# Order of pair transposes and final-layer steps in the last block, with a new home for the late output rows

A Trainium2 kernel in raw Bass, reviewed for correctness before it was run.

## The reference

~~~python
import numpy as np
import jax
import jax.numpy as jnp
def _softmax(x, axis=-1):
    return jax.nn.softmax(x, axis=axis)
def _gelu(x):
    return jax.nn.gelu(x, approximate=True)
def _silu(x):
    return jax.nn.silu(x)
def _sigmoid(x):
    return jax.nn.sigmoid(x)
def _layernorm(x, axis=-1, eps=1e-05):
    m = jnp.mean(x, axis=axis, keepdims=True)
    v = jnp.var(x, axis=axis, keepdims=True)
    return (x - m) / jnp.sqrt(v + eps)
def _scatter_add(tgt, idx, src, axis=0):
    return tgt.at[idx].add(src)
def _segment_sum(src, seg, n):
    return jax.ops.segment_sum(src, seg, n)
kernel_name = 'mk_dlrm_tower_d1_rec_r8_6635b7'
def setup_inputs(seed: int=0):
    np.random.seed(seed)
    _w = jnp.asarray
    def _rec_inputs():
        import jax
        import jax.numpy as jnp
        _tk = jax.random.key(seed)
        ids = jnp.stack([jax.random.randint(jax.random.fold_in(_tk, 200 + f), (2048,), 0, v, jnp.int32) for f, v in enumerate([125000, 1000, 12500, 12500, 12500, 1000, 12500, 1250, 1000, 12500, 1250, 1250, 1000, 1000, 1000, 1250, 12500, 12500, 12500, 1250, 1250, 1000, 1250, 1250, 1000, 1000])], axis=1)
        tbl_0 = 0.05 * jax.random.normal(jax.random.fold_in(_tk, 500 + 0), (125000, 128), jnp.float32)
        tbl_1 = 0.05 * jax.random.normal(jax.random.fold_in(_tk, 500 + 1), (1000, 128), jnp.float32)
        tbl_2 = 0.05 * jax.random.normal(jax.random.fold_in(_tk, 500 + 2), (12500, 128), jnp.float32)
        tbl_3 = 0.05 * jax.random.normal(jax.random.fold_in(_tk, 500 + 3), (12500, 128), jnp.float32)
        tbl_4 = 0.05 * jax.random.normal(jax.random.fold_in(_tk, 500 + 4), (12500, 128), jnp.float32)
        tbl_5 = 0.05 * jax.random.normal(jax.random.fold_in(_tk, 500 + 5), (1000, 128), jnp.float32)
        tbl_6 = 0.05 * jax.random.normal(jax.random.fold_in(_tk, 500 + 6), (12500, 128), jnp.float32)
        tbl_7 = 0.05 * jax.random.normal(jax.random.fold_in(_tk, 500 + 7), (1250, 128), jnp.float32)
        tbl_8 = 0.05 * jax.random.normal(jax.random.fold_in(_tk, 500 + 8), (1000, 128), jnp.float32)
        tbl_9 = 0.05 * jax.random.normal(jax.random.fold_in(_tk, 500 + 9), (12500, 128), jnp.float32)
        tbl_10 = 0.05 * jax.random.normal(jax.random.fold_in(_tk, 500 + 10), (1250, 128), jnp.float32)
        tbl_11 = 0.05 * jax.random.normal(jax.random.fold_in(_tk, 500 + 11), (1250, 128), jnp.float32)
        tbl_12 = 0.05 * jax.random.normal(jax.random.fold_in(_tk, 500 + 12), (1000, 128), jnp.float32)
        tbl_13 = 0.05 * jax.random.normal(jax.random.fold_in(_tk, 500 + 13), (1000, 128), jnp.float32)
        tbl_14 = 0.05 * jax.random.normal(jax.random.fold_in(_tk, 500 + 14), (1000, 128), jnp.float32)
        tbl_15 = 0.05 * jax.random.normal(jax.random.fold_in(_tk, 500 + 15), (1250, 128), jnp.float32)
        tbl_16 = 0.05 * jax.random.normal(jax.random.fold_in(_tk, 500 + 16), (12500, 128), jnp.float32)
        tbl_17 = 0.05 * jax.random.normal(jax.random.fold_in(_tk, 500 + 17), (12500, 128), jnp.float32)
        tbl_18 = 0.05 * jax.random.normal(jax.random.fold_in(_tk, 500 + 18), (12500, 128), jnp.float32)
        tbl_19 = 0.05 * jax.random.normal(jax.random.fold_in(_tk, 500 + 19), (1250, 128), jnp.float32)
        tbl_20 = 0.05 * jax.random.normal(jax.random.fold_in(_tk, 500 + 20), (1250, 128), jnp.float32)
        tbl_21 = 0.05 * jax.random.normal(jax.random.fold_in(_tk, 500 + 21), (1000, 128), jnp.float32)
        tbl_22 = 0.05 * jax.random.normal(jax.random.fold_in(_tk, 500 + 22), (1250, 128), jnp.float32)
        tbl_23 = 0.05 * jax.random.normal(jax.random.fold_in(_tk, 500 + 23), (1250, 128), jnp.float32)
        tbl_24 = 0.05 * jax.random.normal(jax.random.fold_in(_tk, 500 + 24), (1000, 128), jnp.float32)
        tbl_25 = 0.05 * jax.random.normal(jax.random.fold_in(_tk, 500 + 25), (1000, 128), jnp.float32)
        _rk = jax.random.fold_in(_tk, 7)
        r_dense_x = -0.000514642 + 1.00011 * jax.random.normal(jax.random.fold_in(_rk, 101), (2048, 128), jnp.float32)
        W_top1 = 0.0456912 * jax.random.normal(jax.random.fold_in(_tk, 801), (479, 512), jnp.float32)
        W_top2 = 0.0441942 * jax.random.normal(jax.random.fold_in(_tk, 802), (512, 256), jnp.float32)
        W_top3 = 0.0625 * jax.random.normal(jax.random.fold_in(_tk, 803), (256, 1), jnp.float32)
        b_top1 = jnp.zeros((512,), jnp.float32)
        b_top2 = jnp.zeros((256,), jnp.float32)
        return (r_dense_x, ids, tbl_0, tbl_1, tbl_2, tbl_3, tbl_4, tbl_5, tbl_6, tbl_7, tbl_8, tbl_9, tbl_10, tbl_11, tbl_12, tbl_13, tbl_14, tbl_15, tbl_16, tbl_17, tbl_18, tbl_19, tbl_20, tbl_21, tbl_22, tbl_23, tbl_24, tbl_25, W_top1, b_top1, W_top2, b_top2, W_top3)
    r_dense_x, ids, tbl_0, tbl_1, tbl_2, tbl_3, tbl_4, tbl_5, tbl_6, tbl_7, tbl_8, tbl_9, tbl_10, tbl_11, tbl_12, tbl_13, tbl_14, tbl_15, tbl_16, tbl_17, tbl_18, tbl_19, tbl_20, tbl_21, tbl_22, tbl_23, tbl_24, tbl_25, W_top1, b_top1, W_top2, b_top2, W_top3 = _rec_inputs()
    def _L0_rec_setup():
        import jax, jax.numpy as jnp
        import numpy as np
        F = 26
        D = 128
        B = 2048
        _TRIU_I, _TRIU_J = np.triu_indices(F + 1, k=1)
        _TRIU_I = jnp.asarray(_TRIU_I)
        _TRIU_J = jnp.asarray(_TRIU_J)
        key = jax.random.key(seed)
        k1, k2 = jax.random.split(key)
        sparse_x = jax.random.normal(k1, (B, F, D), dtype=jnp.float32)
        dense_x = jax.random.normal(k2, (B, D), dtype=jnp.float32)
        return {'sparse_x': sparse_x, 'dense_x': dense_x}
    _L0_rec_all = _L0_rec_setup()
    _L0_rec_in = {k: v for k, v in _L0_rec_all.items() if k in ()}
    del _L0_rec_all
    return {'r_dense_x': r_dense_x, 'ids': ids, 'tbl_0': tbl_0, 'tbl_1': tbl_1, 'tbl_2': tbl_2, 'tbl_3': tbl_3, 'tbl_4': tbl_4, 'tbl_5': tbl_5, 'tbl_6': tbl_6, 'tbl_7': tbl_7, 'tbl_8': tbl_8, 'tbl_9': tbl_9, 'tbl_10': tbl_10, 'tbl_11': tbl_11, 'tbl_12': tbl_12, 'tbl_13': tbl_13, 'tbl_14': tbl_14, 'tbl_15': tbl_15, 'tbl_16': tbl_16, 'tbl_17': tbl_17, 'tbl_18': tbl_18, 'tbl_19': tbl_19, 'tbl_20': tbl_20, 'tbl_21': tbl_21, 'tbl_22': tbl_22, 'tbl_23': tbl_23, 'tbl_24': tbl_24, 'tbl_25': tbl_25, 'W_top1': W_top1, 'b_top1': b_top1, 'W_top2': W_top2, 'b_top2': b_top2, 'W_top3': W_top3}
def reference(r_dense_x, ids, tbl_0, tbl_1, tbl_2, tbl_3, tbl_4, tbl_5, tbl_6, tbl_7, tbl_8, tbl_9, tbl_10, tbl_11, tbl_12, tbl_13, tbl_14, tbl_15, tbl_16, tbl_17, tbl_18, tbl_19, tbl_20, tbl_21, tbl_22, tbl_23, tbl_24, tbl_25, W_top1, b_top1, W_top2, b_top2, W_top3):
    import jax
    import jax.numpy as jnp
    def _L0_rec_ref(sparse_x, dense_x):
        import jax, jax.numpy as jnp
        import numpy as np
        F = 26
        D = 128
        B = 2048
        _TRIU_I, _TRIU_J = np.triu_indices(F + 1, k=1)
        _TRIU_I = jnp.asarray(_TRIU_I)
        _TRIU_J = jnp.asarray(_TRIU_J)
        combined = jnp.concatenate([sparse_x, dense_x[:, None, :]], axis=1)
        interact = jnp.einsum('bfd,bgd->bfg', combined, combined)
        return interact[:, _TRIU_I, _TRIU_J]
    e = jnp.stack([tbl_0[ids[:, 0]], tbl_1[ids[:, 1]], tbl_2[ids[:, 2]], tbl_3[ids[:, 3]], tbl_4[ids[:, 4]], tbl_5[ids[:, 5]], tbl_6[ids[:, 6]], tbl_7[ids[:, 7]], tbl_8[ids[:, 8]], tbl_9[ids[:, 9]], tbl_10[ids[:, 10]], tbl_11[ids[:, 11]], tbl_12[ids[:, 12]], tbl_13[ids[:, 13]], tbl_14[ids[:, 14]], tbl_15[ids[:, 15]], tbl_16[ids[:, 16]], tbl_17[ids[:, 17]], tbl_18[ids[:, 18]], tbl_19[ids[:, 19]], tbl_20[ids[:, 20]], tbl_21[ids[:, 21]], tbl_22[ids[:, 22]], tbl_23[ids[:, 23]], tbl_24[ids[:, 24]], tbl_25[ids[:, 25]]], axis=1)
    z = _L0_rec_ref(e, r_dense_x)
    z = z.reshape(z.shape[0], -1)
    h = jnp.concatenate([z, r_dense_x], axis=1)
    h = jnp.maximum(h @ W_top1 + b_top1, 0.0)
    h = jnp.maximum(h @ W_top2 + b_top2, 0.0)
    y = h @ W_top3
    return y
_drawn_inputs = setup_inputs
def setup_inputs(seed=0):
    import zlib
    import numpy as np
    out = dict(_drawn_inputs(seed))
    spreads = {'b_top1': (0.0, 0.1), 'b_top2': (0.0, 0.1)}
    factors = {}
    for name, (base, spread) in spreads.items():
        noise = np.random.default_rng([zlib.crc32(name.encode()), seed]).standard_normal(out[name].shape)
        drawn = base * np.exp(spread * noise) if base else spread * noise
        out[name] = jnp.asarray(drawn.astype(out[name].dtype))
    for name, factor in factors.items():
        out[name] = (out[name] * factor).astype(out[name].dtype)
    return out
~~~

## The kernel before

This version passed the check below.

~~~python
from contextlib import ExitStack
import numpy as np
import concourse.bass as bass
from concourse import mybir
P = 128
B = 2048
D = 128
NF = 27
DENSE = 26
QUAD = 32
SPG = P // QUAD
GROUPS = P // SPG
TILES = B // P
BT = 4
NB = TILES // BT
SB = BT * P
ONEHOT = [1, 5, 8, 12, 13, 14, 21, 24, 25]
GATHERED = [f for f in range(26) if f not in ONEHOT]
NG = len(GATHERED)
NO = len(ONEHOT)
OH_ROWS = 1000
OH_K = 8
OH_P = OH_ROWS // OH_K
OH_SPLIT = 112
TCH = 4
TF = (NG + TCH - 1) // TCH
GC = 4
CG = GROUPS // GC
GS = 2
IDB = 3
IR, IW = 3, 172
NS = 4
NX = 0
NA = NO - NX
ND = 1 + NO - NS
COLUMN_OF = GATHERED + ONEHOT[NA:] + ONEHOT[NO - NS:NA] + [DENSE] + ONEHOT[:NO - NS]
NPAIR = NF * (NF - 1) // 2
HALF = (NF - 1) // 2
TOP = NF - HALF
PITCH = NF + HALF
ZK = 3
ZP = NPAIR // ZK
H1, H2 = 512, 256
M1, M2 = H1 // P, H2 // P
F32 = mybir.dt.float32
F32R = mybir.dt.float32r
I32 = mybir.dt.int32
ALU = mybir.AluOpType
ACT = mybir.ActivationFunctionType
JOBS = [(b, 0, SB) for b in range(NB - 1)] + [(NB - 1, 0, 2 * P), (NB - 1, 2 * P, 3 * P)]
TAIL_JOB = (NB - 1, SB - P, SB)
def pair_order():
    return [(g, (g + k) % NF) for g in range(NF) for k in range(1, HALF + 1)]
def top1_row_order():
    first = {}
    for i in range(NF):
        for j in range(i + 1, NF):
            first[(i, j)] = len(first)
    rows = []
    for a, b in pair_order():
        i, j = sorted((COLUMN_OF[a], COLUMN_OF[b]))
        rows.append(first[(i, j)])
    return rows + list(range(NPAIR, NPAIR + D))
def tile_steps(t):
    b, u = divmod(t, BT)
    last = b == NB - 1
    T = [("T", t, c) for c in range(TF)]
    G = [("G", t, c) for c in range(GC)]
    Z = [("Z", t - 1)]
    PL = [("P", t + 1)] if t + 1 < TILES else []
    O = [("O", b + 1, m) for m in range(NO)]
    def L(job):
        return [("L", job, 1, m) for m in range(M1)] + [("L", job, 2, m) for m in range(M2)] + [("L", job, 3, 0)]
    def halves(m, h):
        return [("H", b + 1, m, h)]
    J = L(b - 1) if b else []
    N, E = L(NB - 1), L(NB)
    if t == 0:
        A = [("O", 0, m) for m in range(NA)]
        S = [("S", m) for m in range(NA)]
        return (S[0:4] + A[0:1] + S[4:5] + A[1:2] + S[5:6] + T[0:1] + A[2:3] + S[6:7] + T[1:2] + A[3:4] + S[7:8]
                + T[2:3] + A[4:5] + S[8:9] + T[3:4] + A[5:6] + T[4:5] + A[6:9] + [("P", 0)]
                + O[0:1] + G[0:1] + PL + G[1:2] + O[1:2] + G[2:4])
    if t == TILES - 1:
        return T[0:1] + N[6:7] + T[1:2] + Z + E[0:4] + T[2:3] + E[4:6] + T[3:5] + G
    if last and u == 0:
        return T[0:4] + Z + T[4:5] + G[0:1] + PL + G[1:2] + J[0:1] + G[2:4] + J[1:2]
    if last and u == 1:
        return T[0:1] + J[2:3] + T[1:2] + J[3:4] + Z + T[2:5] + G[0:1] + PL + G[1:2] + J[4:5] + G[2:4] + J[5:6]
    if last:
        return T[0:1] + J[6:7] + T[1:2] + Z + T[2:3] + N[0:3] + T[3:5] + N[3:4] + G[0:1] + PL + G[1:2] + N[4:5] + G[2:4] + N[5:6]
    if u == 0:
        return T[0:2] + O[0:1] + T[2:3] + Z + T[3:5] + O[1:2] + J[0:1] + G[0:1] + PL + G[1:2] + J[1:2] + G[2:4]
    if u == 1 and b == 0:
        return T[0:2] + O[2:3] + T[2:3] + Z + T[3:5] + halves(3, 0) + G[0:1] + PL + G[1:2] + halves(3, 1) + G[2:4]
    if u == 1:
        return T[0:2] + J[2:3] + T[2:3] + O[2:3] + T[3:5] + J[3:4] + Z + G[0:1] + PL + G[1:2] + O[3:4] + G[2:4]
    if u == 2 and b == 0:
        return T[0:4] + Z + O[4:5] + T[4:5] + halves(5, 0) + G[0:1] + PL + G[1:2] + halves(5, 1) + G[2:4]
    if u == 2:
        return T[0:2] + J[4:5] + T[2:4] + Z + T[4:5] + O[4:5] + G[0:1] + PL + G[1:2] + O[5:6] + G[2:4]
    if b == 0:
        return T[0:3] + O[6:7] + T[3:4] + Z + O[7:8] + T[4:5] + halves(8, 0) + G[0:2] + halves(8, 1) + G[2:3] + PL + G[3:4]
    return T[0:2] + J[5:6] + T[2:3] + O[6:7] + T[3:4] + Z + T[4:5] + O[7:8] + J[6:7] + G[0:2] + O[8:9] + G[2:3] + PL + G[3:4]
def beside(step):
    return step[0] == "L" and step[1] >= NB - 2 and step[3] % 2 == 1
END = [("L", NB, 3, 0)]
TAIL = [("L", 1, m) for m in range(M1)] + [("L", 2, m) for m in range(M2)] + [("L", 3, 0)]
def bank_uses():
    steps = [s for t in range(TILES) for s in tile_steps(t) if s[0] in "ZL"] + END
    return [s for s in steps if not beside(s)], [s for s in steps if beside(s)]
BACK_INDEX, PROD_INDEX = [{s: i for i, s in enumerate(uses)} for uses in bank_uses()]
def onehots_of(t):
    return [s[:3] for s in tile_steps(t) if (s[0] == "O" and s[1] > 0) or (s[0] == "H" and s[3] == 0)]
def ahead_of(t):
    return (2, 1, 2, 1) if t == 0 else (0, 6, 0, 0) if t + 1 < TILES and onehots_of(t + 1) else (0, 0, 0, 0)
def order_of(b, m):
    return NO * b + m - NX * (b > 0)
NP = NO * NB - NX
def build(nc, dense_t, ids, ids_t, w1, b1, w2, b2, w3, out, tables):
    with ExitStack() as ctx:
        def sb(name, shape, dt=F32):
            return ctx.enter_context(nc.sbuf_tensor(name, shape, dt))
        def psum(name, shape):
            return ctx.enter_context(nc.psum_tensor(name, shape, F32))
        def sem(name):
            return ctx.enter_context(nc.semaphore(name))
        ct = sb("ct", [P, 2, GROUPS, SPG, QUAD])
        gat = sb("gat", [P, GS, NG, D])
        idx = sb("idx", [P, TILES, NG + NX], I32)
        idb = sb("idb", [P, IDB, IR, IW + 1], I32)
        tab_hi = sb("tab_hi", [P, NO, OH_K, D], F32R)
        tab_lo = sb("tab_lo", [P, NO, OH_K, D], F32R)
        ring = sb("ring", [P, OH_K, IR * IW], F32R)
        oh = sb("oh", [P, 2, ND, SB])
        oh_last = sb("oh_last", [P, NS, SB])
        rowid_i = sb("rowid_i", [P, OH_K], I32)
        rowid = sb("rowid", [P, OH_K])
        ident = sb("ident", [P, P])
        z1_flat = sb("z1", [P, GROUPS * NF])
        z1 = z1_flat[:, :].rearrange("p (g f) -> p g f", f=NF)
        zc = z1_flat[:, 0:NPAIR]
        zc_last = gat[:, (TILES - 2) % GS, 0:TCH, :].rearrange("p i d -> p (i d)")[:, 0:NPAIR]
        z2 = sb("z2", [P, NF, PITCH])
        zt = sb("zt", [P, ZK, SB])
        w1z = sb("w1z", [P, ZK, H1])
        w1d = sb("w1d", [P, H1])
        w2s = sb("w2s", [P, M1, H2])
        w3s = sb("w3s", [P, M2])
        b1s = sb("b1s", [P, M1])
        b2s = sb("b2s", [P, M2])
        h1 = sb("h1", [P, M1, SB])
        h2 = sb("h2", [P, M2, SB])
        front = psum("front", [P, 2, TCH, P])
        prod = psum("prod", [P, SB])
        gram = psum("gram", [P, 4, SB])
        back = psum("back", [P, SB])
        tail_banks = [front[:, i, :, :].rearrange("p f s -> p (f s)") for i in range(2)]
        tail_banks += [gram[:, i, :] for i in range(4)]
        tail_banks += [front[:, 0, 1:TCH, :].rearrange("p f s -> p (f s)")]
        ids_in = sem("ids_in")
        id_rows_in = sem("id_rows_in")
        rows_ready = sem("rows_ready")
        spread = sem("spread")
        spread_copied = sem("spread_copied")
        ids_rest_in = sem("ids_rest_in")
        dense_in = [sem(f"dense_in{i}") for i in range(2)]
        gathered = [[sem(f"gathered{i}_{c}") for c in range(TF)] for i in range(GS)]
        idb_in = [sem(f"idb_in{i}") for i in range(IDB)]
        table_in = [sem(f"table_in{m}") for m in range(NO)]
        weights_in = sem("weights_in")
        rowid_made = sem("rowid_made")
        ident_zeroed = sem("ident_zeroed")
        ident_ready = sem("ident_ready")
        rowid_ready = sem("rowid_ready")
        pads_ready = sem("pads_ready")
        hi_ready = sem("hi_ready")
        halves_copied = sem("halves_copied")
        lo_ready = sem("lo_ready")
        transposed = sem("transposed")
        front_free = sem("front_free")
        built = sem("built")
        used = sem("used")
        prod_free = sem("prod_free")
        placed = sem("placed")
        gram_done = sem("gram_done")
        gram_act = sem("gram_act")
        gram_dve = sem("gram_dve")
        z1_turned = sem("z1_turned")
        z2_wrapped = sem("z2_wrapped")
        pairs_ready = sem("pairs_ready")
        low_turned = sem("low_turned")
        low_wrapped = sem("low_wrapped")
        low_picked = sem("low_picked")
        last_turned = sem("last_turned")
        last_zt_act = sem("last_zt_act")
        last_zt_dve = sem("last_zt_dve")
        back_done = sem("back_done")
        back_free = sem("back_free")
        beside_done = sem("beside_done")
        tail_done = sem("tail_done")
        tail_free = sem("tail_free")
        y_ready = sem("y_ready")
        y_out = sem("y_out")
        def fill_columns(t, c):
            part = (c + TF - 1) % TF if t < BT else c
            return range(part * TCH, min((part + 1) * TCH, NG))
        def extra(t, c):
            return NX if t < BT and c == 0 else 0
        def extra_rows(t, e):
            return oh_last[:, e, t * D:(t + 1) * D]
        def gathers_landed(t, c):
            return sum(len(fill_columns(i, c)) + extra(i, c) for i in range(t % GS, t + 1, GS))
        def raw_table(m):
            if m < 2:
                return gat[0:OH_P, GS - 1, m * OH_K:(m + 1) * OH_K, :].rearrange("p i d -> p (i d)")
            if m < 5:
                return oh[0:OH_P, 1, 2 * (m - 2):2 * (m - 1), :].rearrange("p e s -> p (e s)")
            if m < 6:
                return oh_last[0:OH_P, NX:NX + 2, :].rearrange("p e s -> p (e s)")
            if m < 8:
                return h1[0:OH_P, 2 * (m - 6):2 * (m - 5), :].rearrange("p m s -> p (m s)")
            return zt[0:OH_P, 0:2, :].rearrange("p k s -> p (k s)")
        id_rows = idb[0:NA, 0, :, :].rearrange("p r c -> p (r c)")[:, 0:SB]
        id_rows_f = tab_lo[0:NA, NO - 1, 0:BT, :].rearrange("p k s -> p (k s)")
        pick_row = tab_hi[0:NA, NO - 2:NO, :, :].rearrange("p m k d -> p (m k) d")[:, 2 * OH_K - NA:2 * OH_K, :]
        ids_homes = [h2[:, 0, :], h2[:, 1, :], zt[:, 2, :]]
        def spread_ids(m):
            return gram[:, m % 2, :]
        def table_half(h):
            return gram[0:OH_P, 2 + h, :]
        def gram_bank(n):
            return gram[:, n % 4, 0:CG * NF].rearrange("p (i f) -> p i f", f=NF)
        def products_home(b, m):
            return oh[:, b % 2, 1 + m, :] if m < NO - NS else oh_last[:, (m + NX - (NO - NS)) % NS, :]
        yrow = h1[0:1, 0, :]
        def third(k):
            return (back, prod, gram[:, 2, :])[k][0:ZP, 0:P]
        def wrap(copy):
            return copy(z2[:, TOP:NF, NF:PITCH], z2[:, TOP:NF, 0:HALF])
        block = ctx.enter_context(nc.Block())
        @block.sync
        def _(sp):
            def load_idb(n):
                b, m = divmod(n + NX, NO)
                if n >= NA + IDB:
                    sp.wait_ge(built, OH_K * (n - IDB + 1))
                src = ids_t[m:m + 1, b * IR * IW:(b + 1) * IR * IW].rearrange("a (r c) -> a r c", r=IR)
                sp.dma_start(idb[:, n % IDB, :, 0:IW], src.to_broadcast([P, IR, IW])).then_inc(idb_in[n % IDB], 16)
            def load_dense(b):
                sp.dma_start(oh[:, b % 2, 0, :], dense_t[:, b * SB:(b + 1) * SB]).then_inc(dense_in[b % 2], 16)
            def store(job, columns):
                b, lo, hi = columns
                sp.wait_ge(y_ready, job + 1)
                sp.dma_start(out[b * SB + lo:b * SB + hi, :].rearrange("s a -> a s"), yrow[0:1, lo:hi]
                             ).then_inc(y_out, 16)
            sp.dma_start(idx[:, 0, :], ids[:, 0:NG + NX]).then_inc(ids_in, 16)
            sp.dma_start(id_rows, ids_t[0:NA, 0:SB]).then_inc(id_rows_in, 16)
            for m in range(NO):
                src = tables[ONEHOT[m]].rearrange("(p k) d -> p (k d)", k=OH_K)
                for lo, hi in ((0, OH_SPLIT), (OH_SPLIT, OH_P)):
                    sp.dma_start(raw_table(m)[lo:hi, :], src[lo:hi, :]).then_inc(table_in[m], 16)
                if m == 1:
                    sp.dma_start(idx[:, 1:TILES, :], ids[:, NG + NX:].rearrange("p (t f) -> p t f", f=NG + NX)
                                 ).then_inc(ids_rest_in, 16)
            sp.wait_ge(rows_ready, 2)
            for n in range(NA, NA + IDB):
                load_idb(n)
            load_dense(0)
            sp.dma_start(w1z[0:ZP, :, :], w1[0:NPAIR, :].rearrange("(k p) n -> p k n", p=ZP)).then_inc(weights_in, 16)
            sp.dma_start(w1d[:, :], w1[NPAIR:NPAIR + D, :]).then_inc(weights_in, 16)
            sp.dma_start(w2s[:, :, :], w2.rearrange("(k p) n -> p k n", p=P)).then_inc(weights_in, 16)
            with nc.allow_non_contiguous_dma(reason="small vectors, one element per partition"):
                sp.dma_start(w3s[:, :], w3.rearrange("(k p) n -> p (k n)", p=P)).then_inc(weights_in, 16)
                sp.dma_start(b1s[:, :], b1.rearrange("(k p) -> p k", p=P)).then_inc(weights_in, 16)
                sp.dma_start(b2s[:, :], b2.rearrange("(k p) -> p k", p=P)).then_inc(weights_in, 16)
            sp.wait_ge(lo_ready, NO)
            load_dense(1)
            for b in range(NB):
                for m in range(NO):
                    if order_of(b + 1, m) + IDB < NP:
                        load_idb(order_of(b + 1, m) + IDB)
                    if m == 2 and 2 <= b + 1 < NB:
                        sp.wait_ge(back_done, BACK_INDEX[("L", b - 1, 1, M1 - 1)] + 1)
                        sp.wait_ge(gram_done, GC * (BT * b + 2))
                        sp.wait_ge(placed, BT * b)
                        load_dense(b + 1)
                if b > 0:
                    store(b - 1, JOBS[b - 1])
            for job in range(NB - 1, len(JOBS) - 1):
                store(job, JOBS[job])
            store(len(JOBS), (NB - 1, SB - 2 * P, SB))
            sp.wait_ge(y_out, 16 * len(JOBS))
        @block.gpsimd
        def _(pool):
            def gather(t):
                if t == GS - 1:
                    pool.wait_ge(lo_ready, 2)
                    pool.nop(nofuse=True)
                if t >= GS:
                    pool.wait_ge(transposed, TF * (t - GS + 1))
                    pool.nop(nofuse=True)
                for c in range(TF):
                    for i in fill_columns(t, c):
                        nc.gpsimd.indirect_dma_start(
                            out=gat[:, t % GS, i, :], out_offset=None, in_=tables[GATHERED[i]][:, :],
                            in_offset=bass.IndirectOffsetOnAxis(ap=idx[:, t, i:i + 1], axis=0),
                        ).then_inc(gathered[t % GS][c], 16)
                    for e, f in enumerate(ONEHOT[NA:NA + extra(t, c)]):
                        nc.gpsimd.indirect_dma_start(
                            out=extra_rows(t, e), out_offset=None, in_=tables[f][:, :],
                            in_offset=bass.IndirectOffsetOnAxis(ap=idx[:, t, NG + e:NG + e + 1], axis=0),
                        ).then_inc(gathered[t % GS][c], 16)
            nc.gpsimd.iota(rowid_i[:, :], pattern=[[1, OH_K]], base=0, channel_multiplier=OH_K).then_inc(rowid_made, 1)
            nc.gpsimd.memset(ident[:, :], 0.0).then_inc(ident_zeroed, 1)
            pool.wait_ge(ident_zeroed, 1)
            nc.gpsimd.affine_select(out=ident[:, :], in_=ident[:, :], compare_op=ALU.not_equal, fill=1.0, base=0,
                                    pattern=[[-1, P]], channel_multiplier=1).then_inc(ident_ready, 1)
            nc.gpsimd.memset(ct[:, :, :, :, NF:QUAD], 0.0).then_inc(pads_ready, 1)
            pool.wait_ge(ids_in, 16)
            pool.nop(nofuse=True)
            gather(0)
            pool.wait_ge(ids_rest_in, 16)
            pool.nop(nofuse=True)
            for t in range(1, TILES):
                gather(t)
        @block.tensor
        def _(pe):
            def transpose_fill(t, c):
                cols = fill_columns(t, c)
                pe.wait_ge(gathered[t % GS][c], 16 * gathers_landed(t, c))
                if c >= 2:
                    pe.wait_ge(front_free, TF * t + c - 1)
                for n, col in enumerate(cols):
                    ins = nc.tensor.transpose(front[:, (TF * t + c) % 2, n, :], gat[:, t % GS, col, :], ident[:, :])
                for e in range(extra(t, c)):
                    ins = nc.tensor.transpose(front[:, (TF * t + c) % 2, len(cols) + e, :], extra_rows(t, e), ident[:, :])
                ins.then_inc(transposed, 1)
            def onehot_products(b, m, chunks=range(OH_K)):
                n = order_of(b, m)
                if n == 0:
                    pe.wait_ge(hi_ready, 1)
                    for k in range(OH_K):
                        pe.wait_ge(built, k + 1)
                        nc.tensor.matmul(prod[:, :], tab_hi[0:OH_P, m, k, :], ring[0:OH_P, k, 0:SB],
                                         start=(k == 0), stop=False)
                    pe.wait_ge(lo_ready, 1)
                    for k in range(OH_K):
                        nc.tensor.matmul(prod[:, :], tab_lo[0:OH_P, m, k, :], ring[0:OH_P, k, 0:SB],
                                         start=False, stop=(k == OH_K - 1)).then_inc(used, 1)
                    return
                if b == 0 or (b == 1 and m >= NA):
                    pe.wait_ge(lo_ready, m + 1)
                if n > 0 and chunks[0] == 0 and not (b == 1 and m in (3, 4, 6) or b > 1 and m in (1, 2, 3, 4, 6)):
                    pe.wait_ge(prod_free, n)
                for k in chunks:
                    pe.wait_ge(built, OH_K * n + k + 1)
                    nc.tensor.matmul(prod[:, :], tab_hi[0:OH_P, m, k, :], ring[0:OH_P, k, 0:SB],
                                     start=(k == 0), stop=False)
                    nc.tensor.matmul(prod[:, :], tab_lo[0:OH_P, m, k, :], ring[0:OH_P, k, 0:SB],
                                     start=False, stop=(k == OH_K - 1)).then_inc(used, 1)
            def spread_field(m):
                if m == 0:
                    pe.wait_ge(rows_ready, 2)
                if m >= 2:
                    pe.wait_ge(spread_copied, m - 1)
                nc.tensor.matmul(spread_ids(m), pick_row[:, m, :], id_rows_f, start=True, stop=True).then_inc(spread, 1)
            def gram_chunk(t, c):
                n = GC * t + c
                if n == 0:
                    pe.wait_ge(spread_copied, NA)
                    pe.wait_ge(lo_ready, NO)
                if c == 0:
                    pe.wait_ge(front_free, TF * (t + 1))
                    if t == 0:
                        pe.wait_ge(placed, 1)
                        pe.wait_ge(pads_ready, 1)
                for i in range(CG):
                    for j in range(SPG):
                        one = ct[:, t % 2, c * CG + i, j, :]
                        ins = nc.tensor.matmul(gram_bank(n)[QUAD * j:QUAD * (j + 1), i, :], one, one[:, 0:NF],
                                               start=True, stop=True)
                ins.then_inc(gram_done, 1)
            def bank_clear(step):
                if step in PROD_INDEX:
                    pe.wait_ge(prod_free, NP + PROD_INDEX[step])
                elif BACK_INDEX[step] > 0:
                    pe.wait_ge(back_free, BACK_INDEX[step])
            def last_back(job, n):
                return max(BACK_INDEX.get(("L", job, n, m), 0) for m in range((M1, M2)[n - 1]))
            def inputs_ready(job, n):
                if n == 1:
                    b, _, hi = JOBS[job]
                    pe.wait_ge(back_free, BACK_INDEX[("Z", BT * b + hi // P - 1)] + 1)
                    return
                pe.wait_ge(back_free, last_back(job, n - 1) + 1)
                last = ("L", job, n - 1, (M1, M2)[n - 2] - 1)
                if last in PROD_INDEX:
                    pe.wait_ge(prod_free, NP + PROD_INDEX[last] + 1)
            def turn_pairs(t):
                pe.wait_ge(pairs_ready, t + 1)
                if t >= BT and (t + 1) % BT:
                    bank_clear(("Z", t))
                for k in range(ZK):
                    ins = nc.tensor.transpose(back[0:ZP, k * P:(k + 1) * P], zc[:, k * ZP:(k + 1) * ZP], ident[:, :])
                ins.then_inc(back_done, 1)
            def dense_part(bank, columns, m):
                b, lo, hi = columns
                nc.tensor.matmul(bank[:, 0:hi - lo], w1d[:, m * P:(m + 1) * P], oh[:, b % 2, 0, lo:hi], start=True, stop=False)
            def turn_last_pairs():
                pe.wait_ge(pairs_ready, TILES)
                pe.wait_ge(low_picked, 1)
                pe.wait_ge(back_free, BACK_INDEX[END[0]])
                pe.wait_ge(prod_free, NP + len(PROD_INDEX))
                for k in range(ZK):
                    nc.tensor.transpose(third(k), zc_last[:, k * ZP:(k + 1) * ZP], ident[:, :]).then_inc(last_turned, 1)
            def layer_block(bank, columns, n, m):
                b, lo, hi = columns
                units = slice(m * P, (m + 1) * P)
                dst = bank[:, 0:hi - lo]
                if n == 1:
                    if columns != TAIL_JOB:
                        dense_part(bank, columns, m)
                    for k in range(ZK):
                        if columns == TAIL_JOB and m == 0:
                            pe.wait_ge((last_zt_act, last_zt_dve, last_zt_act)[k], (1, 1, 2)[k])
                        ins = nc.tensor.matmul(dst, w1z[0:ZP, k, units], zt[0:ZP, k, lo:hi],
                                               start=False, stop=(k == ZK - 1))
                elif n == 2:
                    for k in range(M1):
                        ins = nc.tensor.matmul(dst, w2s[:, k, units], h1[:, k, lo:hi], start=(k == 0), stop=(k == M1 - 1))
                else:
                    for k in range(M2):
                        for j in range((hi - lo) // P):
                            ins = nc.tensor.matmul(bank[QUAD * j:QUAD * j + 1, 0:P], w3s[:, k:k + 1],
                                                   h2[:, k, lo + j * P:lo + (j + 1) * P],
                                                   start=(k == 0), stop=(k == M2 - 1))
                return ins
            def layer_step(job, n, m):
                if (job, n, m) == (0, 1, 0):
                    pe.wait_ge(weights_in, 16 * 6)
                if m == 0:
                    inputs_ready(job, n)
                if m > 0 or n > 1 and BACK_INDEX[("L", job, n, m)] > last_back(job, n - 1) + 1:
                    bank_clear(("L", job, n, m))
                if beside(("L", job, n, m)):
                    layer_block(prod, JOBS[job], n, m).then_inc(beside_done, 1)
                else:
                    layer_block(back, JOBS[job], n, m).then_inc(back_done, 1)
            pe.wait_ge(ident_ready, 1)
            for t in range(TILES):
                for kind, *q in tile_steps(t):
                    if kind == "T":
                        transpose_fill(*q)
                    elif kind == "S":
                        spread_field(*q)
                    elif kind == "O":
                        onehot_products(*q)
                    elif kind == "H":
                        b, m, h = q
                        onehot_products(b, m, range(h * OH_K // 2, (h + 1) * OH_K // 2))
                    elif kind == "G":
                        gram_chunk(*q)
                    elif kind == "Z":
                        turn_pairs(*q)
                    elif kind == "L":
                        layer_step(*q)
            for m in range(M1):
                if m == 2:
                    pe.wait_ge(gram_act, GC // 2 * (TILES - 1) + 1)
                    pe.wait_ge(gram_dve, GC // 2 * (TILES - 1) + 1)
                dense_part(tail_banks[m], TAIL_JOB, m)
            turn_last_pairs()
            for m in range(M1):
                layer_block(tail_banks[m], TAIL_JOB, 1, m).then_inc(tail_done, 1)
            _, lo, hi = TAIL_JOB
            for k in range(M1):
                pe.wait_ge(tail_free, k + 1)
                for m in range(M2):
                    ins = nc.tensor.matmul(tail_banks[M1 + m][:, 0:P], w2s[:, k, m * P:(m + 1) * P], h1[:, k, lo:hi],
                                           start=(k == 0), stop=(k == M1 - 1))
                    if k == M1 - 1:
                        ins.then_inc(tail_done, 1)
            layer_step(*END[0][1:])
            for k in range(M2):
                pe.wait_ge(tail_free, M1 + k + 1)
                ins = nc.tensor.matmul(tail_banks[M1 + M2][0:1, 0:P], w3s[:, k:k + 1], h2[:, k, lo:hi],
                                       start=(k == 0), stop=(k == M2 - 1))
            ins.then_inc(tail_done, 1)
        @block.scalar
        def _(act):
            def split_high(m):
                act.wait_ge(table_in[m], 32)
                nc.scalar.copy(tab_hi[0:OH_P, m, :, :].rearrange("p k d -> p (k d)"), raw_table(m)).then_inc(hi_ready, 1)
            def copy_halves(m):
                act.wait_ge(table_in[m], 32)
                if m > 0:
                    act.wait_ge(lo_ready, m)
                for h in range(2):
                    nc.scalar.copy(table_half(h), raw_table(m)[:, h * SB:(h + 1) * SB]).then_inc(halves_copied, 1)
            def copy_products(b, m):
                n = order_of(b, m)
                act.wait_ge(used, OH_K * (n + 1))
                if (b, m) == (1, 0):
                    act.wait_ge(lo_ready, 5)
                if b > 0 and m == NO - NS:
                    act.wait_ge(placed, BT * b)
                nc.scalar.copy(products_home(b, m), prod[:, :]).then_inc(prod_free, 1)
            def place_columns(t):
                b, u = divmod(t, BT)
                if u == 0:
                    act.wait_ge(prod_free, order_of(b + 1, 0))
                    act.wait_ge(dense_in[b % 2], 16 * (b // 2 + 1))
                if t >= 2:
                    act.wait_ge(gram_done, GC * (t - 1))
                src = oh[:, b % 2, :, u * P:(u + 1) * P].rearrange("p e (j g) -> p e j g", j=SPG)
                nc.scalar.copy(ct[:, t % 2, :, :, NG + NS:NF].rearrange("p g j e -> p e j g"), src)
                first = NX if b == 0 else 0
                src = oh_last[:, first:NS, u * P:(u + 1) * P].rearrange("p e (j g) -> p e j g", j=SPG)
                nc.scalar.copy(ct[:, t % 2, :, :, NG + first:NG + NS].rearrange("p g j e -> p e j g"), src
                               ).then_inc(placed, 1)
            def copy_fill(t, c):
                act.wait_ge(transposed, TF * t + c + 1)
                cols = fill_columns(t, c)
                n = len(cols) + extra(t, c)
                src = front[:, (TF * t + c) % 2, 0:n, :].rearrange("p f (j g) -> p f j g", j=SPG)
                nc.scalar.copy(ct[:, t % 2, :, :, cols.start:cols.start + n].rearrange("p g j f -> p f j g"), src
                               ).then_inc(front_free, 1)
            def copy_gram(t, c):
                act.wait_ge(gram_done, GC * t + c + 1)
                if c == 0 and t > 0:
                    act.wait_ge(z1_turned, t)
                nc.scalar.copy(z1[:, c * CG:(c + 1) * CG, :], gram_bank(GC * t + c)).then_inc(gram_act, 1)
            def copy_pairs(t):
                u = t % BT
                if t == 0:
                    act.wait_ge(lo_ready, NO)
                act.wait_ge(back_done, BACK_INDEX[("Z", t)] + 1)
                nc.scalar.copy(zt[0:ZP, :, u * P:(u + 1) * P], back[0:ZP, 0:ZK * P].rearrange("p (k s) -> p k s", k=ZK)
                               ).then_inc(back_free, 1)
            def finish_block(bank, columns, job, n, m, free):
                _, lo, hi = columns
                if n < 3:
                    h, bias = ((h1, b1s), (h2, b2s))[n - 1]
                    if (n, m) == (1, 0) and 0 < job < NB:
                        act.wait_ge(y_out, 16 * job)
                    nc.scalar.activation(h[:, m, lo:hi], bank[:, 0:hi - lo], ACT.Relu, bias=bias[:, m:m + 1]
                                         ).then_inc(free, 1)
                else:
                    for j in range((hi - lo) // P):
                        ins = nc.scalar.copy(yrow[0:1, lo + j * P:lo + (j + 1) * P], bank[QUAD * j:QUAD * j + 1, 0:P])
                    ins.then_inc(y_ready, 1)
                    if free is not tail_free:
                        act.wait_ge(y_ready, job + 1)
                        act.nop(nofuse=True).then_inc(free, 1)
            def finish_step(job, n, m):
                if (job, n, m) == (0, 1, 0):
                    act.wait_ge(weights_in, 16 * 6)
                if beside(("L", job, n, m)):
                    act.wait_ge(beside_done, PROD_INDEX[("L", job, n, m)] + 1)
                    finish_block(prod, JOBS[job], job, n, m, prod_free)
                else:
                    act.wait_ge(back_done, BACK_INDEX[("L", job, n, m)] + 1)
                    finish_block(back, JOBS[job], job, n, m, back_free)
            def copy_spread(m):
                act.wait_ge(spread, m + 1)
                if m >= 3:
                    act.wait_ge(built, OH_K * (m - 2))
                nc.scalar.copy(ids_homes[m % 3], spread_ids(m)).then_inc(spread_copied, 1)
            for m in range(3):
                copy_spread(m)
            split_high(0)
            copy_halves(0)
            split_high(1)
            for t in range(TILES):
                for kind, *q in tile_steps(t):
                    if kind == "T":
                        copy_fill(*q)
                    elif kind == "O":
                        if q[0] == 0:
                            if q[1] + 1 < NO:
                                copy_halves(q[1] + 1)
                            if q[1] + 2 < NO:
                                split_high(q[1] + 2)
                        copy_products(*q)
                        if q[0] == 0 and q[1] + 3 < NA:
                            copy_spread(q[1] + 3)
                        if tuple(q) == (0, NA - 1):
                            for m in range(NA + 1, NO):
                                copy_halves(m)
                    elif kind == "H" and q[2] == 1:
                        copy_products(*q[:2])
                    elif kind == "P":
                        place_columns(*q)
                    elif kind == "G" and q[1] % 2 == 0:
                        copy_gram(*q)
                    elif kind == "Z":
                        copy_pairs(*q)
                    elif kind == "L":
                        finish_step(*q)
            act.wait_ge(low_turned, 1)
            wrap(nc.scalar.copy).then_inc(low_wrapped, 1)
            act.wait_ge(low_wrapped, 1)
            nc.scalar.copy(zc_last[:, TOP * HALF:NPAIR].rearrange("p (g k) -> p g k", k=HALF), windows(z2, TOP, HALF)
                           ).then_inc(low_picked, 1)
            for k in (0, 2):
                act.wait_ge(last_turned, k + 1)
                nc.scalar.copy(zt[0:ZP, k, SB - P:SB], third(k)).then_inc(last_zt_act, 1)
            for i, (_, n, m) in enumerate(TAIL):
                if i == M1 + M2:
                    finish_step(*END[0][1:])
                act.wait_ge(tail_done, i + 1)
                finish_block(tail_banks[i], TAIL_JOB, len(JOBS), n, m, tail_free)
        @block.vector
        def _(dve):
            def split_low(m):
                dve.wait_ge(hi_ready, m + 1)
                for h in range(2):
                    dve.wait_ge(halves_copied, 2 * m + h + 1)
                    rows = slice(h * OH_K // 2, (h + 1) * OH_K // 2)
                    ins = nc.vector.tensor_sub(tab_lo[0:OH_P, m, rows, :].rearrange("p k d -> p (k d)"), table_half(h),
                                               tab_hi[0:OH_P, m, rows, :].rearrange("p k d -> p (k d)"))
                ins.then_inc(lo_ready, 1)
            def build_chunk(b, m, k):
                n = order_of(b, m)
                if b == 0:
                    if k == 0:
                        dve.wait_ge(spread_copied, m + 1)
                    if n > 0:
                        dve.wait_ge(used, OH_K * (n - 1) + k + 1)
                    nc.vector.tensor_scalar(ring[0:OH_P, k, 0:SB], ids_homes[m % 3][0:OH_P, :], rowid[0:OH_P, k:k + 1], None,
                                            ALU.is_equal).then_inc(built, 1)
                    return
                if k == 0:
                    dve.wait_ge(idb_in[n % IDB], 16 * ((n - NA) // IDB + 1))
                dve.wait_ge(used, OH_K * (n - 1) + k + 1)
                nc.vector.tensor_scalar(ring[0:OH_P, k, :], idb[0:OH_P, n % IDB, :, 0:IW], rowid[0:OH_P, k:k + 1], None,
                                        ALU.is_equal).then_inc(built, 1)
            def copy_gram(t, c):
                dve.wait_ge(gram_done, GC * t + c + 1)
                if c == 1 and t > 0:
                    dve.wait_ge(z1_turned, t)
                nc.vector.tensor_copy(z1[:, c * CG:(c + 1) * CG, :], gram_bank(GC * t + c)).then_inc(gram_dve, 1)
            def pick_pairs(t):
                dve.wait_ge(gram_act, GC // 2 * (t + 1))
                dve.wait_ge(gram_dve, GC // 2 * (t + 1))
                if t > 0:
                    dve.wait_ge(pairs_ready, t)
                nc.vector.transpose(z2[:, :, 0:QUAD], z1[:, :, :].rearrange("p g f -> p f g")).then_inc(z1_turned, 1)
                dve.wait_ge(z1_turned, t + 1)
                wrap(nc.vector.tensor_copy).then_inc(z2_wrapped, 1)
                if t > 0:
                    dve.wait_ge(back_done, BACK_INDEX[("Z", t - 1)] + 1)
                nc.vector.tensor_copy(zc[:, 0:TOP * HALF].rearrange("p (g k) -> p g k", k=HALF), windows(z2, 0, TOP))
                dve.wait_ge(z2_wrapped, t + 1)
                nc.vector.tensor_copy(zc[:, TOP * HALF:NPAIR].rearrange("p (g k) -> p g k", k=HALF),
                                      windows(z2, TOP, HALF)).then_inc(pairs_ready, 1)
            def pick_last_pairs():
                dve.wait_ge(gram_act, GC // 2 * TILES)
                dve.wait_ge(gram_dve, GC // 2 * TILES)
                dve.wait_ge(pairs_ready, TILES - 1)
                nc.vector.transpose(z2[:, TOP:NF, 0:QUAD], z1[:, :, TOP:NF].rearrange("p g f -> p f g")).then_inc(low_turned, 1)
                nc.vector.transpose(z2[:, 0:TOP, 0:QUAD], z1[:, :, 0:TOP].rearrange("p g f -> p f g")).then_inc(z1_turned, 1)
                dve.wait_ge(z1_turned, TILES)
                nc.vector.tensor_copy(zc_last[:, 0:TOP * HALF].rearrange("p (g k) -> p g k", k=HALF), windows(z2, 0, TOP)
                                      ).then_inc(pairs_ready, 1)
                dve.wait_ge(last_turned, 2)
                nc.vector.tensor_copy(zt[0:ZP, 1, SB - P:SB], third(1)).then_inc(last_zt_dve, 1)
            dve.wait_ge(rowid_made, 1)
            nc.vector.tensor_copy(rowid[:, :], rowid_i[:, :]).then_inc(rowid_ready, 1)
            dve.wait_ge(rowid_ready, 1)
            dve.wait_ge(ident_ready, 1)
            nc.vector.tensor_copy(pick_row, ident[0:NA, 0:NA].unsqueeze(2).to_broadcast([NA, NA, P])).then_inc(rows_ready, 1)
            dve.wait_ge(id_rows_in, 16)
            nc.vector.tensor_copy(id_rows_f, id_rows).then_inc(rows_ready, 1)
            def build(field, lo, hi):
                _, b, m = field
                for k in range(lo, hi):
                    build_chunk(b, m, k)
            build(("O", 0, 0), 0, OH_K)
            split_low(0)
            for m in range(1, NA):
                split_low(m)
                build(("O", 0, m), 0, OH_K)
            for m in range(NA, NO):
                split_low(m)
            made = 0
            for t in range(TILES):
                fields = onehots_of(t)
                if t > 0 and not (t % BT == 0 and fields):
                    pick_pairs(t - 1)
                if fields:
                    build(fields[0], made, OH_K)
                if t > 0 and t % BT == 0 and fields:
                    pick_pairs(t - 1)
                for field in fields[1:]:
                    build(field, 0, OH_K)
                made = 0
                for c in range(GC):
                    if c % 2:
                        copy_gram(t, c)
                    if ahead_of(t)[c]:
                        build(onehots_of(t + 1)[0], made, made + ahead_of(t)[c])
                    made += ahead_of(t)[c]
            pick_last_pairs()
def windows(z2, row, n):
    flat = z2[:, :, :].rearrange("p g f -> p (g f)")
    start = row * PITCH + row + 1
    rows = flat[:, start:start + (n - 1) * (PITCH + 1) + HALF]
    return bass.AP(tensor=rows.tensor, offset=rows.offset, ap=[list(rows.ap[0]), [PITCH + 1, n], [1, HALF]])
def kernel(**inputs):
    import concourse.bacc as bacc
    from concourse.bass_utils import run_bass_kernel_spmd as run
    nc = bacc.Bacc("TRN2", target_bir_lowering=False, num_devices=1, dynamic_dma_scratch_size=8192)
    laid = {
        "dense_t": np.asarray(inputs["r_dense_x"]).T,
        "ids": np.asarray(inputs["ids"])[:, GATHERED + ONEHOT[NA:]].reshape(TILES, P, NG + NX).transpose(1, 0, 2).reshape(P, -1),
        "ids_t": np.pad(np.asarray(inputs["ids"]).T[ONEHOT].reshape(NO, NB, SB), ((0, 0), (0, 0), (0, IR * IW - SB))
                        ).reshape(NO, NB * IR * IW),
        "w1": np.asarray(inputs["W_top1"])[top1_row_order()],
        "b1": inputs["b_top1"],
        "w2": inputs["W_top2"],
        "b2": inputs["b_top2"],
        "w3": inputs["W_top3"],
    }
    for f in range(26):
        laid[f"tbl_{f}"] = inputs[f"tbl_{f}"]
    arrays, aps = {}, {}
    for name, a in laid.items():
        a = np.ascontiguousarray(a)
        arrays["in_" + name] = a
        aps[name] = nc.dram_tensor("in_" + name, a.shape, mybir.dt.from_np(a.dtype), kind="ExternalInput").ap()
    out = nc.dram_tensor("out_y", (B, 1), F32, kind="ExternalOutput").ap()
    tables = [aps.pop(f"tbl_{f}") for f in range(26)]
    build(nc, out=out, tables=tables, **aps)
    r = run(nc, [arrays], core_ids=[0])
    return r.results[0]["out_y"]
~~~

## The change

In the last block, the pair transpose of the previous tile is issued before the final layer of the previous job, so layer 1 of the next job finds its inputs in `zt` sooner. In tile 13 the transpose moves later, past two more fills. The output row of jobs 2 and later leaves `h1` for product columns of `oh` that block 2 no longer needs. Job 3 can then write `h1` without waiting for the store of job 2.

~~~diff
--- before.py
+++ after.py
@@ -81,15 +81,15 @@
         return (S[0:4] + A[0:1] + S[4:5] + A[1:2] + S[5:6] + T[0:1] + A[2:3] + S[6:7] + T[1:2] + A[3:4] + S[7:8]
                 + T[2:3] + A[4:5] + S[8:9] + T[3:4] + A[5:6] + T[4:5] + A[6:9] + [("P", 0)]
                 + O[0:1] + G[0:1] + PL + G[1:2] + O[1:2] + G[2:4])
     if t == TILES - 1:
-        return T[0:1] + N[6:7] + T[1:2] + Z + E[0:4] + T[2:3] + E[4:6] + T[3:5] + G
+        return T[0:2] + Z + N[6:7] + E[0:4] + T[2:3] + E[4:6] + T[3:5] + G
     if last and u == 0:
         return T[0:4] + Z + T[4:5] + G[0:1] + PL + G[1:2] + J[0:1] + G[2:4] + J[1:2]
     if last and u == 1:
-        return T[0:1] + J[2:3] + T[1:2] + J[3:4] + Z + T[2:5] + G[0:1] + PL + G[1:2] + J[4:5] + G[2:4] + J[5:6]
+        return T[0:1] + J[2:3] + T[1:3] + J[3:4] + T[3:4] + Z + T[4:5] + G[0:1] + PL + G[1:2] + J[4:5] + G[2:4] + J[5:6]
     if last:
-        return T[0:1] + J[6:7] + T[1:2] + Z + T[2:3] + N[0:3] + T[3:5] + N[3:4] + G[0:1] + PL + G[1:2] + N[4:5] + G[2:4] + N[5:6]
+        return T[0:2] + Z + J[6:7] + T[2:3] + N[0:3] + T[3:5] + N[3:4] + G[0:1] + PL + G[1:2] + N[4:5] + G[2:4] + N[5:6]
     if u == 0:
         return T[0:2] + O[0:1] + T[2:3] + Z + T[3:5] + O[1:2] + J[0:1] + G[0:1] + PL + G[1:2] + J[1:2] + G[2:4]
     if u == 1 and b == 0:
         return T[0:2] + O[2:3] + T[2:3] + Z + T[3:5] + halves(3, 0) + G[0:1] + PL + G[1:2] + halves(3, 1) + G[2:4]
@@ -232,9 +232,10 @@
         def gram_bank(n):
             return gram[:, n % 4, 0:CG * NF].rearrange("p (i f) -> p i f", f=NF)
         def products_home(b, m):
             return oh[:, b % 2, 1 + m, :] if m < NO - NS else oh_last[:, (m + NX - (NO - NS)) % NS, :]
-        yrow = h1[0:1, 0, :]
+        def yrow(job):
+            return h1[0:1, 0, :] if job < NB - 2 else oh[0:1, NB % 2, 1 if job == NB - 2 else 2, :]
         def third(k):
             return (back, prod, gram[:, 2, :])[k][0:ZP, 0:P]
         def wrap(copy):
             return copy(z2[:, TOP:NF, NF:PITCH], z2[:, TOP:NF, 0:HALF])
@@ -251,9 +252,9 @@
                 sp.dma_start(oh[:, b % 2, 0, :], dense_t[:, b * SB:(b + 1) * SB]).then_inc(dense_in[b % 2], 16)
             def store(job, columns):
                 b, lo, hi = columns
                 sp.wait_ge(y_ready, job + 1)
-                sp.dma_start(out[b * SB + lo:b * SB + hi, :].rearrange("s a -> a s"), yrow[0:1, lo:hi]
+                sp.dma_start(out[b * SB + lo:b * SB + hi, :].rearrange("s a -> a s"), yrow(job)[0:1, lo:hi]
                              ).then_inc(y_out, 16)
             sp.dma_start(idx[:, 0, :], ids[:, 0:NG + NX]).then_inc(ids_in, 16)
             sp.dma_start(id_rows, ids_t[0:NA, 0:SB]).then_inc(id_rows_in, 16)
             for m in range(NO):
@@ -541,15 +542,15 @@
             def finish_block(bank, columns, job, n, m, free):
                 _, lo, hi = columns
                 if n < 3:
                     h, bias = ((h1, b1s), (h2, b2s))[n - 1]
-                    if (n, m) == (1, 0) and 0 < job < NB:
+                    if (n, m) == (1, 0) and 0 < job < NB - 1:
                         act.wait_ge(y_out, 16 * job)
                     nc.scalar.activation(h[:, m, lo:hi], bank[:, 0:hi - lo], ACT.Relu, bias=bias[:, m:m + 1]
                                          ).then_inc(free, 1)
                 else:
                     for j in range((hi - lo) // P):
-                        ins = nc.scalar.copy(yrow[0:1, lo + j * P:lo + (j + 1) * P], bank[QUAD * j:QUAD * j + 1, 0:P])
+                        ins = nc.scalar.copy(yrow(job)[0:1, lo + j * P:lo + (j + 1) * P], bank[QUAD * j:QUAD * j + 1, 0:P])
                     ins.then_inc(y_ready, 1)
                     if free is not tail_free:
                         act.wait_ge(y_ready, job + 1)
                         act.nop(nofuse=True).then_inc(free, 1)
~~~

## The check

The check is the build for the chip, then a run in the instruction-level simulator with its race detector on. The run must end, and the outputs must be finite and agree with the reference within bounds. The ways it can end:

A. it passes
B. a data race: two accesses to the same memory (SBUF, PSUM or DRAM) that nothing orders, a PSUM bank conflict among them
C. a semaphore race: a wait that different increments can meet, or an increment or clear that is not ordered with a wait and can change what the wait sees
D. deadlock or hang: instructions wait on each other for ever, whether the build finds the cycle, the simulator stops, or the run times out
E. NaN or inf turns up in an output or on the way
F. wrong values: finite, but they differ from the reference by more than the check allows
G. a read of memory that was never written or still holds another tile's data, or an access out of bounds
H. the build refuses the kernel: no space, an operand or instruction that the hardware rules do not allow, or a check of the builder such as low-precision accumulation
I. the chip stops the program with an error

## The review, before the run

**Output row.** `yrow(job)` is `h1[0:1, 0, :]` for jobs 0 and 1, `oh[0:1, 0, 1, :]` for job 2, and `oh[0:1, 0, 2, :]` for jobs 3, 4 and the tail (5).
- Those `oh` columns hold products m=0 and m=1 of blocks 0 and 2. Their last reader is `place_columns(11)`, run by ScalarE in tile 10. Job 2's row is written in tile 14 by the same engine, after waits on PE work that itself waited on later `front_free` increments. Safe.
- `load_dense` writes only column 0, block 3 uses half 1, and the raw tables sit in half 1. Safe.
- Jobs 3, 4 and 5 use disjoint ranges 0:256, 256:384 and 384:512. The last store reads 256:512 of one row after `y_ready` 6. Safe.

**Relaxed `y_out` wait.** Jobs 1 and 2 still wait for 16 and 32, which covers both stores that read `h1`. Job 3 has no store to wait for. Five stores give 80, the value of the final wait. Stores 2 and 3 may now be in flight together, but no partial count is awaited after that. PE finishes job 2's layer 2 before job 3's layer 1, so `h1` is not overwritten early.

**`zt` and `z1`.** `Z12` still follows J3, the last reader of job 2's `zt`. Each Z still precedes the same tile's G0, so `zc` is read before `z1` is refilled. Safe.

**Deadlock.** PE and ScalarE walk the same list, and the indices are recomputed from it. `Z13` waits for J4 to be freed, J6 for `Z13`, `Z14` for N4, and N6 for `Z14`. None of these is circular.

**PSUM bank `back`.** This place deserves the least trust. Its late sequence was `J4, J6, Z13, N0, N2, N4, N6, Z14, E0`. It is now `J4, Z13, J6, N0, N2, N4, Z14, N6, E0`.

`layer_step` calls `bank_clear` only under `if m > 0 or n > 1 and ...`. A first block (n=1, m=0) therefore relies on `inputs_ready` alone. That waits for `BACK_INDEX[("Z", BT * b + hi // P - 1)] + 1`, meaning the job's last pair transpose has been copied out. This also clears the bank only if that Z is the use of `back` directly before the layer block. The old order had that property: `Z13` then N0, `Z14` then E0. The new order breaks it twice.

- N0 = (3,1,0): hi is 256, so it waits for `back_free >= idx(Z13)+1`. J6 has index idx(Z13)+1, so a clear bank needs idx(Z13)+2. Only T2 lies between J6 and N0 on PE. It waits for `front_free` 71, the copy of fill (14,0), which ScalarE does before it handles J6. Nothing orders N0 after the read of J6.
- E0 = (4,1,0): hi is 384, so it waits for `idx(Z14)+1`. N6's own `bank_clear` has already waited for that value, so E0's wait passes at once. E0 follows N6 directly on PE.

In both cases ScalarE is to read `back[QUAD * j:QUAD * j + 1, 0:P]` into `yrow`. PE meanwhile may issue `dense_part` with `start=True` over all 128 partitions of `back`, columns 0:256 for N0 and 0:128 for E0. The bytes overlap, and the increment of `back_free` after the read is not awaited. The PSUM page of the Trainium skill states that a TensorE write and a ScalarE read of one bank and quadrant at the same time are an error that the hardware does not arbitrate.

Had the race gone unseen, y of job 2 or 3 could hold layer 1 partial sums. The detector should report the unordered write and read first, at N0 in tile 14. A wait for `back_free >= BACK_INDEX[("L", job, 1, 0)]` would close it.

**Numerics, shapes.** Matmul operands and dtypes are unchanged. The new row views are `[1, 512]`, as before.

Chances: A 4, B 87, C 2, D 2, E 0.5, F 3, G 0.5, H 0.5, I 0.5.

Forecast: B.

## The result

The version failed with a data race.

~~~text
PsumBankConflict: PSUM bank conflict (core 0): Activation READ(back) and the earlier PE WRITE(back) both use PSUM bank 7, partitions 0-31, and nothing orders them: the earlier instruction is PE instruction #2769 and engine Activation is only synchronized with PE instructions through #2761. Two engines may not access one 2048-byte PSUM bank within the same 32-partition quadrant at the same time, reads included and whether or not their bytes overlap (here partitions 0-127 on PE and 0-0 on Activation): the bank is one single-ported RAM per partition and the hardware does not arbitrate. On trn2 the NEFF runs to completion and NRT reports TRAINIUM_NC_ERROR_TYPE_PSUM_COLLISION (NRT_EXEC_COMPLETED_WITH_ERR, code 1004), a colliding read can return corrupted data and a colliding Activation or DVE write is mostly dropped; measured for every pairing of a PE write, an Activation read or write and a DVE read or write in one block, clean across quadrants and across banks. Order the two with a semaphore wait, or put them on different banks. (neuron-cc's scheduler fences such pairs, in a pass concourse does not run; Tile serializes the accesses to each PSUM bank.)
Prior Instruction I-4298 :  PE Matmult out=[dt.float32@back_set:[[512, 128], [1, 256]]] in=[dt.float32@zt_set+1024:[[1536, 117], [1, 256]], dt.float32@w1z_set+1024:[[1536, 117], [1, 128]]] start_tensor_calc=False stop_tensor_calc=True tile_size=(128, 128) tile_position=(0, 0)  update:S[back_done]++1
Current Instruction I-5210 : ACT TensorCopy wait:S[back_done]>=32 out=[dt.float32@oh_set+512:[[6144, 1], [1, 128]]] in=[dt.float32@back_set:[[512, 1], [1, 128]]] 
~~~

## The repair

A later version passed the same check. Against the failing version:

~~~diff
--- before.py
+++ after.py
@@ -387,14 +387,15 @@
                     pe.wait_ge(prod_free, NP + PROD_INDEX[step])
                 elif BACK_INDEX[step] > 0:
                     pe.wait_ge(back_free, BACK_INDEX[step])
-            def last_back(job, n):
-                return max(BACK_INDEX.get(("L", job, n, m), 0) for m in range((M1, M2)[n - 1]))
-            def inputs_ready(job, n):
+            def last_input(job, n):
                 if n == 1:
                     b, _, hi = JOBS[job]
-                    pe.wait_ge(back_free, BACK_INDEX[("Z", BT * b + hi // P - 1)] + 1)
+                    return BACK_INDEX[("Z", BT * b + hi // P - 1)]
+                return max(BACK_INDEX.get(("L", job, n - 1, m), 0) for m in range((M1, M2)[n - 2]))
+            def inputs_ready(job, n):
+                pe.wait_ge(back_free, last_input(job, n) + 1)
+                if n == 1:
                     return
-                pe.wait_ge(back_free, last_back(job, n - 1) + 1)
                 last = ("L", job, n - 1, (M1, M2)[n - 2] - 1)
                 if last in PROD_INDEX:
                     pe.wait_ge(prod_free, NP + PROD_INDEX[last] + 1)
@@ -442,7 +443,7 @@
                     pe.wait_ge(weights_in, 16 * 6)
                 if m == 0:
                     inputs_ready(job, n)
-                if m > 0 or n > 1 and BACK_INDEX[("L", job, n, m)] > last_back(job, n - 1) + 1:
+                if m > 0 or BACK_INDEX[("L", job, n, m)] > last_input(job, n) + 1:
                     bank_clear(("L", job, n, m))
                 if beside(("L", job, n, m)):
                     layer_block(prod, JOBS[job], n, m).then_inc(beside_done, 1)
~~~

## Why

**The fault.** Two changed schedule lines reorder the uses of the PSUM bank `back`. In tile 14 `T[0:2] + Z + J[6:7] + T[2:3] + N[0:3]` puts job 2's last layer (J6) between `Z13` and job 3's first block (N0). In tile 15 `T[0:2] + Z + N[6:7] + E[0:4]` puts N6 between `Z14` and E0. The guard in `layer_step` did not follow:

`if m > 0 or n > 1 and BACK_INDEX[("L", job, n, m)] > last_back(job, n - 1) + 1:`

A block with n=1, m=0 never reaches `bank_clear`. It relies on `inputs_ready`, which waits only until the job's last pair transpose has been copied out. That also clears the bank only when this Z is the use of `back` directly before the block. The old order had this property at N0 and E0.

**The arithmetic.** Steps on `back` before `Z13` are Z0 to Z12 (13), jobs 0 and 1 (7 each), and J0, J2, J4 of job 2 (its odd steps go to `prod`). That is 30. So `Z13` has index 30, J6 has 31 and N0 has 32.

- ScalarE's read for J6 waits for `back_done` 32, the wait printed in the message.
- PE's J6 waits for `back_free` 31 through `bank_clear`.
- N0 waits for `BACK_INDEX[Z13] + 1`, which is 31 again, so the wait passes at once. Safety needs 32, the increment after J6's read.

**Matching the message.** The prior matmul reads `zt` at 1024 with 256 columns and `w1z` at 1024 with 128. This is k=2, m=0 of a job with lo=0 and 256 columns, which only job 3 has. It is the last matmul of N0. The current instruction writes `oh` at 512, which is `yrow(2)` with j=0, so it is J6's first copy.

ScalarE is synchronised with PE through #2761. If waits take no number, J6's eight matmuls end there, T2's four transposes follow, and N0's four matmuls end at #2769, the number reported.

**The repair.** `last_input` returns the Z index when n is 1, and the condition loses its `n > 1 and`. For N0, 32 > 30 + 1 holds, so `bank_clear` waits for `back_free` 32. ScalarE raises that count by a nop placed after `act.wait_ge(y_ready, job + 1)`, hence after the copies out of `back`.

For E0, `Z14` is 35, N6 is 36 and E0 is 37. Since 37 > 36, PE now waits for 37 where it waited for 36. N6's own `bank_clear` had already waited for 36, so E0 had the same gap.

The first blocks of jobs 0, 1 and 2 directly follow their Z on `back`, so they get no extra wait. This is a cure: a semaphore now orders the read before the write. The schedule itself stays.

**Lines that play no part.** In the repair, the rewriting of `inputs_ready` leaves every value it waits for unchanged, and for n>1 `last_input(job, n)` equals the old `last_back(job, n - 1)`. In the change, the new `yrow` homes, the weaker `y_out` wait and the move of `Z12` in tile 13 all remain in the version that passed.

**Not settled.** Only the N0 pair was reported. The E0 gap is shown by the code, and no run shows it alone. The message does not show whether any output value would have been wrong.

## On a chip

It can do harm on a chip: the PSUM page of the Trainium skill says a TensorE write and a ScalarE read of one bank and quadrant at the same time are not arbitrated, end in error 1004 and can return wrong data. The code adds that a read which comes after N0's write would put layer 1 sums into job 2's output row. Whether the two meet on silicon depends on timing that no run shows.

## The review in hindsight

The review was right in the letter, the bank, the tile and the pair of steps. It got there by writing out the old and new order of uses of `back` and comparing N0's wait, `idx(Z13)+1`, with the value a clear bank needs, `idx(Z13)+2`.

It also closed the obvious way out. T2, the only PE step between J6 and N0, waits for `front_free` 71, which ScalarE reaches before it handles J6, so that wait does not order N0 after J6's read.

Its proposed wait, `back_free >= BACK_INDEX[("L", job, 1, 0)]`, is the value the repair's `bank_clear` uses at N0 and E0. The places it called safe, among them the output row and the relaxed `y_out` wait, stand unchanged in the version that passed. The evidence shows no real flaw in it.

## What to carry to other kernels

When a schedule is reordered, list the uses of each shared PSUM bank in the new order and check that each writer waits for the reader of the use directly before it. A wait for a block's input is not in itself a wait for the bank: here it cleared `back` because the producer of that input was also the bank's previous user, and the new order ended that. Look hardest at guards with a special case that skips the bank wait, such as the first block of a layer, because a new order can void the special case without touching it. A PE write and a ScalarE read of one bank and quadrant need a semaphore between them.
